# A change to a kernel

A Trainium2 kernel in Tile. Each change is traced through the code before it is run; then its result is given, and at the end why.

## The kernel

This version passes the check below.

~~~python
from collections import defaultdict
from contextlib import ExitStack
from functools import partial
from types import SimpleNamespace
import concourse.bass as bass
import concourse.tile as tile
from concourse import mybir
from concourse._compat import with_exitstack
F32 = mybir.dt.float32
AF = mybir.ActivationFunctionType
ALU = mybir.AluOpType
AX = mybir.AxisListType
PSUM = bass.MemoryType.PSUM
DRAM = bass.MemoryType.DRAM
P = 128
T = 512
DG = 32
SQ = 4
NP = 16
CC = 8
KEEP = 4
LAG = 7
EPS = 1e-5
@with_exitstack
def kernel_body(ctx: ExitStack, tc: tile.TileContext, a: dict, out: bass.AP):
    nc = tc.nc
    x = a["x"]
    B, C, H, W = x.shape
    L = H * W
    NCH = L // T
    DI = a["mlp_w1T"].shape[1]
    NH = DI // P
    NS = (a["x_wT"].shape[1] - a["dt_wT"].shape[0]) // 2
    NG = NS // SQ
    ND = P // DG
    R = a["dt_wT"].shape[0]
    NX = R + 2 * NS
    KC = a["conv_wT"].shape[0]
    HALO = KC - 1
    WF = W // 2 + 1
    NF = a["wg_wT"].shape[1]
    cpool = ctx.enter_context(tc.tile_pool(name="const", bufs=1))
    dpool = ctx.enter_context(tc.tile_pool(name="dram", bufs=1, space=DRAM))
    spool = ctx.enter_context(tc.tile_pool(name="stats", bufs=2))
    opool = ctx.enter_context(tc.tile_pool(name="outs", bufs=2, space=DRAM))
    def const(name, shape, src):
        t = cpool.tile(shape, F32, tag=name, name=name)
        nc.sync.dma_start(out=t, in_=src)
        return t
    def col(name):
        n = a[name].shape[0] // P
        return const(name, [P, n], a[name].rearrange("(j p) -> p j", p=P))
    def first_constants(s):
        s.b1 = col("mlp_b1")
        s.w2 = const("w2", [P, NH, C], a["mlp_w2T"].rearrange("(j p) c -> p j c", p=P))
        s.b2 = col("mlp_b2")
        win = s.win = const("win", [P, 2 * DI], a["in_wT"])
        wck = s.wck = const("wck", [P, KC, DI], a["conv_wT"].partition_broadcast(P))
        s.cb = col("conv_b")
        s.wx = const("wx", [P, NH, NX], a["x_wT"].rearrange("(j p) r -> p j r", p=P))
        s.wdt = const("wdt", [R, DI], a["dt_wT"])
        s.bdt = col("dt_b")
        s.ident = const("ident", [P, P], a["c_ident"])
        alog = const("alog", [P, NH * NG * ND], a["alog_q"])
        dvec = col("D")
        s.sel = const("sel", [P, DG], a["c_sel"])
        for t in range(KC):
            nc.vector.tensor_mul(wck[:, t, :], win[:, 0:DI], wck[:, t, :])
        amat = s.amat = cpool.tile([P, NH * NG * ND], F32, tag="amat", name="amat")
        nc.scalar.activation(amat, alog, AF.Exp)
        nc.vector.tensor_scalar_mul(amat, amat, -1.0)
        s.diag = cpool.tile([P, NH, P], F32, tag="diag", name="diag")
        for j in range(NH):
            nc.vector.tensor_scalar_mul(s.diag[:, j, :], s.ident, dvec[:, j : j + 1])
    def later_constants(s):
        s.wo = const("wo", [P, NH, C], a["out_wT"].rearrange("(j p) c -> p j c", p=P))
        s.gnw = col("gn_w")
        s.gnb = col("gn_b")
        s.g0 = const("g0", [P, P], a["c_g0"])
        s.g1 = const("g1", [P, P], a["c_g1"])
        s.gam = col("gn_gamma")
        s.bet = col("gn_beta")
        s.wagg = const("wagg", [P, 2, C], a["agg_wT"].rearrange("(j p) o -> p j o", p=P))
        s.bagg = col("agg_b")
        s.wwg = const("wwg", [P, NF], a["wg_wT"])
        s.bwg = const("bwg", [P, NF], a["wg_b"].partition_broadcast(P))
        s.resw = const("resw", [P, 1], a["residual_weight"].partition_broadcast(P))
        s.eps = cpool.tile([P, 1], F32, tag="eps", name="eps")
        nc.vector.memset(s.eps, EPS)
        s.ones = cpool.tile([P, P], F32, tag="ones", name="ones")
        nc.vector.memset(s.ones, 1.0)
    def later_products(s, psum):
        weff0 = s.weff0 = cpool.tile([P, C], F32, tag="weff0", name="weff0")
        nc.vector.tensor_scalar_mul(weff0, s.wagg[:, 0, :], s.gam[:, 0:1])
        nc.vector.scalar_tensor_tensor(weff0, s.wagg[:, 1, :], s.gam[:, 1:2], weff0, ALU.mult, ALU.add)
        s.bias0 = cpool.tile([P, 1], F32, tag="bias0", name="bias0")
        pb0 = psum("bias0")
        for j in range(2):
            nc.tensor.matmul(pb0[:, 0:1], s.wagg[:, j, :], s.bet[:, j : j + 1], start=j == 0, stop=j == 1)
        nc.vector.tensor_add(s.bias0, pb0[:, 0:1], s.bagg)
    w1 = const("w1", [P, DI], a["mlp_w1T"])
    wts = [cpool.tile([P, NF], F32, tag=f"wts{b}", name=f"wts{b}") for b in range(B)]
    x1 = [dpool.tile([C, H, W], F32, tag=f"x1_{b}", name=f"x1_{b}") for b in range(B)]
    x1flat = [t.rearrange("c h w -> c (h w)") for t in x1]
    xflat = x.rearrange("b c h w -> b c (h w)")
    stats, outs = {}, {}
    shared = SimpleNamespace(**{k: v for k, v in locals().items() if k not in ("ctx", "tc")})
    block0(tc, shared)
    block1(tc, shared)
def block0(tc, s):
    nc, B, NCH, NH, NS, NG, ND, R, NX, KC, HALO, C, L, NF, DI = (
        s.nc, s.B, s.NCH, s.NH, s.NS, s.NG, s.ND, s.R, s.NX, s.KC, s.HALO, s.C, s.L, s.NF, s.DI,
    )
    NT = T // P
    with ExitStack() as ctx:
        def pool(name, bufs, **kw):
            return ctx.enter_context(tc.tile_pool(name=name, bufs=bufs, **kw))
        p1 = pool("p1", 1)
        p2 = pool("p2", 2)
        hpool = pool("hb", 4)
        tiny = pool("tiny", 2)
        dbc = pool("dbc", 2, space=DRAM)
        psp = pool("psp", 2, space=PSUM)
        psy = pool("psy", 1, space=PSUM)
        pst = pool("pst", 1, space=PSUM)
        psd = pool("psd", 1, space=PSUM)
        def psum(n):
            return psp.tile([P, T], F32, tag="pp", name=f"pp_{n}")
        def turn_bank(n):
            return pst.tile([P, T], F32, tag="pt", name=f"pt_{n}")
        st = {}
        stats, outs = s.stats, s.outs
        def pre(k):
            b, i = divmod(k, NCH)
            d = st[k] = {}
            ps = {}
            def load():
                xt = d["xt"] = p1.tile([P, T], F32, tag="xt", name=f"xt_{k}")
                (nc.sync if k else nc.scalar).dma_start(out=xt, in_=s.xflat[b, :, i * T : (i + 1) * T])
            def h1_mm():
                for j in range(NH):
                    ps["h", j] = psum(f"h1_{k}_{j}")
                    nc.tensor.matmul(ps["h", j], s.w1[:, j * P : (j + 1) * P], d["xt"], start=True, stop=True)
            def h1_act():
                d["h1"] = p1.tile([P, NH, T], F32, tag="hd", name=f"h1_{k}")
                for j in range(NH):
                    nc.scalar.activation(d["h1"][:, j, :], ps["h", j], AF.Relu, bias=s.b1[:, j : j + 1])
            def xm_mm():
                ps["xm"] = psum(f"xm_{k}")
                for j in range(NH):
                    nc.tensor.matmul(ps["xm"], s.w2[:, j, :], d["h1"][:, j, :], start=j == 0, stop=j == NH - 1)
            def xm_act():
                xm = d["xm"] = p2.tile([P, HALO + T], F32, tag="xm", name=f"xm_{k}")
                if i == 0:
                    nc.vector.memset(xm[:, 0:HALO], 0.0)
                else:
                    nc.scalar.copy(xm[:, 0:HALO], st[k - 1]["xm"][:, T : T + HALO])
                nc.scalar.activation(xm[:, HALO:], ps["xm"], AF.Identity, bias=s.b2)
            def z_mm():
                for j in range(NH):
                    ps["z", j] = psum(f"z_{k}_{j}")
                    w = s.win[:, DI + j * P : DI + (j + 1) * P]
                    nc.tensor.matmul(ps["z", j], w, d["xm"][:, HALO:], start=True, stop=True)
            def z_act():
                d["zs"] = p2.tile([P, NH, T], F32, tag="zs", name=f"zs_{k}")
                for j in range(NH):
                    nc.scalar.copy(d["zs"][:, j, :], ps["z", j])
            def cv_mm(j):
                ps["cv", j] = psum(f"cv_{k}_{j}")
                for t in range(KC):
                    w = s.wck[:, t, j * P : (j + 1) * P]
                    nc.tensor.matmul(ps["cv", j], w, d["xm"][:, t : t + T], start=t == 0, stop=t == KC - 1)
            def silu_act():
                u = d["u"] = p2.tile([P, NH, T], F32, tag="u", name=f"u_{k}")
                for j in range(NH):
                    nc.scalar.activation(u[:, j, :], ps["cv", j], AF.Silu, bias=s.cb[:, j : j + 1])
            def z_silu():
                nc.scalar.activation(d["zs"], d["zs"], AF.Silu)
            def xd_mm():
                ps["xd"] = turn_bank(f"xd_{k}")
                for j in range(NH):
                    nc.tensor.matmul(
                        ps["xd"][0:NX, :], s.wx[:, j, :], d["u"][:, j, :], start=j == 0, stop=j == NH - 1
                    )
            def xd_act():
                xd = d["xd"] = p2.tile([NX, T], F32, tag="xd", name=f"xd_{k}")
                nc.scalar.copy(xd, ps["xd"][0:NX, :])
                bc = d["bc"] = dbc.tile([2, NS, T], F32, tag="bc", name=f"bc_{k}")
                nc.sync.dma_start(out=bc.rearrange("q s t -> (q s) t"), in_=xd[R:NX, :])
            def bc_load():
                for q, tag in enumerate("BC"):
                    t = d[tag] = p2.tile([P, NG - 1 + q, T], F32, tag=f"r{tag}", name=f"r{tag}_{k}")
                    rows = d["bc"][q, (1 - q) * SQ :, :].rearrange("(g s) t -> s g t", s=SQ)
                    for m in range(SQ):
                        nc.sync.dma_start(out=t[m * DG : (m + 1) * DG], in_=rows[m].partition_broadcast(DG))
            def dt_mm():
                for j in range(NH):
                    ps["dt", j] = psum(f"dt_{k}_{j}")
                    nc.tensor.matmul(
                        ps["dt", j], s.wdt[:, j * P : (j + 1) * P], d["xd"][0:R, :], start=True, stop=True
                    )
            def dt_act():
                delta = d["delta"] = p1.tile([P, NH, T], F32, tag="hd", name=f"delta_{k}")
                d["dd"] = dbc.tile([2, DI, T], F32, tag="dd", name=f"dd_{k}")
                for j in range(NH):
                    nc.scalar.activation(delta[:, j, :], ps["dt", j], AF.Softplus, bias=s.bdt[:, j : j + 1])
                for j in range(NH):
                    nc.sync.dma_start(out=d["dd"][0, j * P : (j + 1) * P, :], in_=delta[:, j, :])
            def xd_turn():
                ps["xt"] = turned(f"xdt_{k}")
                for t in range(NT):
                    nc.tensor.transpose(ps["xt"][:, t, 0:NX], d["xd"][:, t * P : (t + 1) * P], s.ident[0:NX, 0:NX])
            def xd_turn_act():
                d["xdt"] = p1.tile([P, NT, NX], F32, tag="xdt", name=f"xdt_{k}")
                nc.scalar.copy(d["xdt"], ps["xt"][:, :, 0:NX])
            def du_turn(h):
                ps["dut"] = turned(f"dut_{k}_{h}")
                for t in range(2):
                    for j in range(NH):
                        at = (2 * h + t) * P
                        nc.tensor.transpose(
                            ps["dut"][:, 2 * t + j, :], d["du"][:, j, at : at + P], s.ident
                        )
            def bt_act(h, n0, n1):
                if h == n0 == 0:
                    d["bt"] = p2.tile([P, NT, NH * ND, SQ, DG], F32, tag="bt", name=f"bt_{k}")
                for n in range(n0, n1):
                    t, q = divmod(n, SQ)
                    src = ps["dut"][:, 2 * t : 2 * t + 2, :].rearrange("p j (g d) -> p (j g) d", d=DG)
                    nc.scalar.activation(
                        d["bt"][:, 2 * h + t, :, q, :], src, AF.Copy, scale=d["xdt"][:, 2 * h + t, R + q : R + q + 1]
                    )
            def du_pool(j):
                if j == 0:
                    d["du"] = p1.tile([P, NH, T], F32, tag="du", name=f"du_{k}")
                du = d["du"][:, j, :]
                nc.gpsimd.tensor_tensor(du, d["delta"][:, j, :], d["u"][:, j, :], ALU.mult)
                nc.sync.dma_start(out=d["dd"][1, j * P : (j + 1) * P, :], in_=du)
            def rep_load(j):
                for q, tag in enumerate(("delta", "du")):
                    t = d[tag, j] = p2.tile([P, ND, T], F32, tag=f"r{tag}", name=f"r{tag}_{k}_{j}")
                    rows = d["dd"][q, j * P : (j + 1) * P, :].rearrange("(g d) t -> d g t", d=DG)
                    for m in range(SQ):
                        nc.sync.dma_start(out=t[m * DG : (m + 1) * DG], in_=rows)
            return [
                (-9, "pe", load), (-7, "pe", h1_mm), (-6, "act", h1_act), (-5, "pe", xm_mm), (-4, "act", xm_act),
                (0, "pe", partial(cv_mm, 0)), (1, "pe", partial(cv_mm, 1)), (2, "act", silu_act),
                (NP - 3, "pe", z_mm), (NP - 1, "act", z_act), (NP + 2, "act", z_silu), (3, "pe", xd_mm), (4, "act", xd_act), (5, "pe", dt_mm), (5, "pe", xd_turn),
                (5, "act", bc_load), (6, "act", dt_act), (7, "act", xd_turn_act), (7, "pool", partial(du_pool, 0)),
                (7, "pool", partial(du_pool, 1)), (8, "pe", partial(du_turn, 0)), (9, "act", partial(rep_load, 0)),
                (8, "pool", partial(bt_act, 0, 0, 1)), (9, "act", partial(bt_act, 0, 1, 5)),
                (10, "act", partial(bt_act, 0, 5, 8)), (11, "pe", partial(du_turn, 1)),
                (11, "pool", partial(bt_act, 1, 0, 1)), (12, "act", partial(bt_act, 1, 1, 2)),
                (13, "act", partial(bt_act, 1, 2, 5)), (14, "act", partial(bt_act, 1, 5, 8)),
                (16, "pe", partial(rep_load, 1)),
            ]
        def turned(n):
            return pst.tile([P, NT, P], F32, tag="pt", name=f"pt_{n}")
        def norming(k):
            return k >= NCH and 2 <= k % NCH < 2 + NCH // 2
        def place(r, p):
            return (p - r) % ND
        def by_vector(k, j, r, p):
            if norming(k):
                return p > 1 and (j, r, p) != (1, 2, 2)
            return p > 1 or (k % 2 == 1 and (j, r, p) == (1, 2, 1))
        def dbu(u):
            k, r = divmod(u, NH * NG)
            j, r = divmod(r, NG)
            d = st[k]
            hb = d["hb", j, r] = hpool.tile([P, ND, T], F32, tag="hb", name=f"hb_{k}_{j}_{r}")
            p = 1
            while p < NG:
                m = place(r, p)
                n = min(NG - p, ND - m)
                nc.gpsimd.tensor_tensor(
                    hb[:, p : p + n, :], d["du", j][:, m : m + n, :], d["B"][:, p - 1 : p - 1 + n, :], ALU.mult
                )
                p += n
        def pair(n):
            k, r = divmod(n, NP)
            u, p = divmod(r, ND // 2)
            j, r = divmod(u, NG)
            return k, j, r, 2 * p
        def dbu_turn(n):
            k, j, r, p = pair(n)
            d = st[k]
            if p == 0:
                b = d["b0"] = psd.tile([P, T], F32, tag="b0", name=f"b0_{k}_{j}_{r}")
                for t in range(NT):
                    src = d["bt"][:, t, j * ND + place(r, 0), :, :].rearrange("p s d -> p (s d)")
                    nc.tensor.transpose(b[:, t * P : (t + 1) * P], src, s.ident)
        def exps(n):
            k, j, r, p = pair(n)
            d = st[k]
            d["da", p] = [
                (psd if p + q else p2).tile([P, T], F32, tag=f"da{p + q}", name=f"da{p + q}_{k}_{j}_{r}")
                for q in range(2)
            ]
            for q in range(2):
                m = place(r, p + q)
                c = (j * NG + p + q) * ND + m
                nc.scalar.activation(d["da", p][q], d["delta", j][:, m, :], AF.Exp, scale=s.amat[:, c : c + 1])
        def scans(n):
            k, j, r, p = pair(n)
            d = st[k]
            hb = d["hb", j, r]
            das = d.pop(("da", p))
            dve = [q for q in range(2) if by_vector(k, j, r, p + q)]
            pool = [q for q in range(2) if q not in dve]
            last = d["last", j, r, p] = tiny.tile([P, 2], F32, tag=f"st{j}_{r}_{p}", name=f"st_{k}_{j}_{r}_{p}")
            if pool:
                h = p2.tile([P, 2, T], F32, tag="h", name=f"h_{k}_{j}_{r}_{p}", bufs=3)
            for q in range(2):
                b = hb[:, p + q, :] if p + q else d.pop("b0")
                init = 0.0 if k % NCH == 0 else st[k - 1]["last", j, r, p][:, q : q + 1]
                o = das[q] if q in dve else h[:, q, :]
                nc.vector.tensor_tensor_scan(o, das[q], b, init, ALU.mult, ALU.add)
            for q in dve:
                nc.vector.tensor_tensor(hb[:, p + q, :], das[q], d["C"][:, p + q, :], ALU.mult)
                nc.scalar.copy(last[:, q : q + 1], das[q][:, T - 1 : T])
            if pool:
                q = slice(pool[0], pool[-1] + 1)
                ps = slice(p + pool[0], p + pool[-1] + 1)
                nc.gpsimd.tensor_tensor(hb[:, ps, :], h[:, q, :], d["C"][:, ps, :], ALU.mult)
                todo[n + 1, "late"].append(partial(nc.scalar.copy, last[:, q], h[:, q, T - 1]))
        def sums(u):
            k, r = divmod(u, NH * NG)
            j, r = divmod(r, NG)
            d = st[k]
            if r == 0:
                y = d["y", j] = psy.tile([P, T], F32, tag="y", name=f"y_{k}_{j}")
                nc.tensor.matmul(y, s.diag[:, j, :], d["u"][:, j, :], start=True, stop=False)
            y = d["y", j]
            for p in range(ND):
                m = place(r, p)
                nc.tensor.matmul(
                    y[m * DG : (m + 1) * DG, :], s.sel, d["hb", j, r][:, p, :], start=False, stop=r == NG - 1
                )
        def post(k):
            b, i = divmod(k, NCH)
            d = st[k]
            def gate(j):
                nc.vector.tensor_mul(d["zs"][:, j, :], d["zs"][:, j, :], d["y", j])
            def o_mm():
                d["po"] = psum(f"o_{k}")
                for j in range(NH):
                    nc.tensor.matmul(d["po"], s.wo[:, j, :], d["zs"][:, j, :], start=j == 0, stop=j == NH - 1)
            def o_act():
                if i == 0:
                    stats[b] = s.spool.tile([P, NCH, 6], F32, tag="stats", name=f"stats_{b}")
                    outs[b] = s.opool.tile([C, L], F32, tag="ob", name=f"ob_{b}")
                d["o"] = p2.tile([P, T], F32, tag="o", name=f"o_{k}", bufs=3)
                nc.scalar.copy(d["o"], d["po"])
                nc.sync.dma_start(out=outs[b][:, i * T : (i + 1) * T], in_=d["o"])
            def o_stats():
                nc.vector.bn_stats(stats[b][:, i, :], d["o"])
                st.pop(k - 1, None)
            return [
                (26, "dve", partial(gate, 0)), (34, "dve", partial(gate, 1)), (36, "pe", o_mm), (37, "act", o_act),
                (50, "dve", o_stats),
            ]
        n_chunks = B * NCH
        todo = defaultdict(list)
        for k in range(n_chunks):
            for at, phase, f in pre(k) + post(k):
                todo[at + (k - 1) * NP, phase].append(f)
        todo[min(n for n, _ in todo), "end"].append(partial(s.first_constants, s))
        todo[4, "end"].append(partial(s.later_constants, s))
        todo[8, "end"].append(partial(s.later_products, s, psum))
        io = SimpleNamespace(big=p2, bufs=3, small=p1, psum=psum)
        def norm(i):
            c = (2 + i // 2) * NP
            return c - 3 + i % 2, c + 2, c + 3
        def agg(i):
            c = (2 + NCH // 2 + i // 2) * NP
            if c < NCH * NP:
                return c + 4, c + 7, c + 8, None
            c = i * NP
            return c + 9, c + 15, c + 15, turn_bank
        for b in range(B - 1):
            for at, phase, f in finish(s, io, b, NP + 7, norm, agg):
                todo[at + (b + 1) * NCH * NP, phase].append(f)
        for n in range(n_chunks * NP):
            todo[n - 1, "exps"].append(partial(exps, n))
            todo[n - 1, "turn"].append(partial(dbu_turn, n))
            todo[n, "scans"].append(partial(scans, n))
            if n % 2 == 0:
                todo[n - 2, "dbu"].append(partial(dbu, n // 2))
            else:
                todo[n + 2, "sums"].append(partial(sums, n // 2))
        slots = [n for n, _ in todo]
        with tc.manual_schedule():
            for n in range(min(slots), max(slots) + 1):
                for phase in ("turn", "sums", "pe", "exps", "late", "act", "pool", "dbu", "gate", "scans", "dve", "end"):
                    for f in todo[n, phase]:
                        f()
def group_norm(s, io, b, mat, which, stat, at, then):
    nc = s.nc
    g = {}
    def small(n, m=1):
        g[n] = io.small.tile([P, m], F32, tag=n, name=f"{n}_{which}_{b}")
        return g[n]
    def aggregate():
        nc.vector.bn_aggr(small("mv", 2), stat().rearrange("p n q -> p (n q)"))
    def mean_mm():
        ps = g["ps"] = io.psum(f"gm_{which}_{b}")
        nc.tensor.matmul(ps[:, 0:1], getattr(s, mat), g["mv"][:, 0:1], start=True, stop=True)
    def spread_act():
        mv = g["mv"]
        nc.scalar.copy(small("mean"), g["ps"][:, 0:1])
        q = small("q")
        nc.scalar.activation(q, mv[:, 0:1], AF.Square, scale=-1.0, bias=g["mean"])
        nc.scalar.activation(q, q, AF.Identity, bias=mv[:, 1:2])
    def var_mm():
        ps = g["ps"] = io.psum(f"gv_{which}_{b}")
        nc.tensor.matmul(ps[:, 0:1], getattr(s, mat), g["q"], start=True, stop=True)
    def root_act():
        nc.scalar.activation(small("rstd"), g["ps"][:, 0:1], AF.Sqrt, bias=s.eps)
    def invert():
        nc.vector.reciprocal(g["rstd"], g["rstd"])
        then(g["mean"], g["rstd"])
    return [
        (at, "dve", aggregate), (at, "end", mean_mm), (at + 1, "act", spread_act), (at + 3, "pe", var_mm),
        (at + 3, "act", root_act), (at + 3, "dve", invert),
    ]
def finish(s, io, b, first, norm, agg, add="dve"):
    nc, NCH, C, L, NF = s.nc, s.NCH, s.C, s.L, s.NF
    stats, outs = s.stats, s.outs
    g = {}
    def start(mean, rstd):
        for n in ("scale", "bias"):
            g[n] = io.small.tile([P, 1], F32, tag=n, name=f"{n}_{b}")
        nc.scalar.activation(g["scale"], s.gnw, AF.Identity, scale=rstd)
        nc.scalar.activation(g["bias"], mean, AF.Identity, scale=g["scale"])
        nc.scalar.activation(g["bias"], g["bias"], AF.Identity, scale=-1.0, bias=s.gnb)
        g["stat"] = io.small.tile([P, NCH, 6], F32, tag="stats1", name=f"stats1_{b}")
    def norm_load(i):
        xr = g["x", i] = io.big.tile([P, T], F32, tag="xr", name=f"xr_{b}_{i}")
        o = g["o", i] = io.big.tile([P, T], F32, tag="o", name=f"of_{b}_{i}", bufs=io.bufs)
        nc.sync.dma_start(out=xr, in_=s.xflat[b, :, i * T : (i + 1) * T])
        nc.sync.dma_start(out=o, in_=outs[b][:, i * T : (i + 1) * T])
    def norm_act(i):
        g["n", i] = io.psum(f"n_{b}_{i}")
        nc.scalar.activation(g["n", i], g["o", i], AF.Silu, bias=g["bias"], scale=g["scale"])
    def norm_dve(i):
        o = g["o", i]
        nc.vector.tensor_add(o, g.pop(("n", i)), g.pop(("x", i)))
        nc.sync.dma_start(out=s.x1flat[b][:, i * T : (i + 1) * T], in_=o)
    def norm_stats(i):
        nc.vector.bn_stats(g["stat"][:, i, :], g.pop(("o", i)))
    def middle(mean, rstd):
        g["mean"] = mean
        g["weff"] = io.small.tile([P, C], F32, tag="weff", name=f"weff_{b}")
        nc.scalar.activation(g["weff"], s.weff0, AF.Identity, scale=rstd)
        g["acc"] = io.small.tile([P, NCH], F32, tag="acc", name=f"acc_{b}")
    def bias_mm():
        g["ps"] = io.psum(f"bv_{b}")
        nc.tensor.matmul(g["ps"][:, 0:1], g["weff"], g["mean"], start=True, stop=True)
    def bias_act():
        g["bv"] = io.small.tile([P, 1], F32, tag="bv", name=f"bv_{b}")
        nc.scalar.activation(g["bv"], g["ps"][:, 0:1], AF.Identity, scale=-1.0, bias=s.bias0)
    def agg_load(i):
        x1 = g["x1", i] = io.big.tile([P, T], F32, tag="xr", name=f"x1_{b}_{i}")
        nc.sync.dma_start(out=x1, in_=s.x1flat[b][:, i * T : (i + 1) * T])
    def agg_mm(i, home):
        ps = g["pa", i] = (home or io.psum)(f"agg_{b}_{i}")
        nc.tensor.matmul(ps, g["weff"], g.pop(("x1", i)), start=True, stop=True)
    def agg_act(i):
        ps = g.pop(("pa", i))
        nc.scalar.activation(ps, ps, AF.Relu, bias=g["bv"], accum_out=g["acc"][:, i : i + 1])
    def pool_dve():
        g["pooled"] = io.small.tile([P, 1], F32, tag="pooled", name=f"pooled_{b}")
        nc.vector.reduce_sum(g["pooled"], g["acc"], axis=AX.X)
    def pool_act():
        g["pbc"] = io.small.tile([P, P], F32, tag="pbc", name=f"pbc_{b}")
        nc.scalar.activation(g["pbc"], s.ones, AF.Identity, scale=g["pooled"])
    def logits_mm():
        g["ps"] = io.psum(f"lg_{b}")
        nc.tensor.matmul(g["ps"][:, 0:NF], g["pbc"], s.wwg, start=True, stop=True)
    def logits_dve():
        lg = g["lg"] = io.small.tile([P, NF], F32, tag="lg", name=f"lg_{b}")
        mx = g["mx"] = io.small.tile([P, 1], F32, tag="mx", name=f"mx_{b}")
        nc.vector.scalar_tensor_tensor(lg, g["ps"][:, 0:NF], 1.0 / L, s.bwg, ALU.mult, ALU.add)
        nc.vector.reduce_max(mx, lg, axis=AX.X)
    def softmax_act():
        mx, lg = g["mx"], g["lg"]
        nc.scalar.mul(mx, mx, -1.0)
        total = g["total"] = io.small.tile([P, 1], F32, tag="total", name=f"total_{b}")
        nc.scalar.activation(lg, lg, AF.Exp, bias=mx, accum_out=total)
    def softmax_dve():
        nc.vector.reciprocal(g["total"], g["total"])
    def weights_act():
        nc.scalar.activation(s.wts[b], g["lg"], AF.Identity, scale=g["total"])
    todo = group_norm(s, io, b, "g0", 0, lambda: stats[b], first, start)
    for i in range(NCH):
        at = norm(i)
        todo += [
            (at[0], "pe", partial(norm_load, i)), (at[1], "act", partial(norm_act, i)),
            (at[2], add, partial(norm_dve, i)), (at[2], "end", partial(norm_stats, i)),
        ]
    c = at[2] + 5
    todo += group_norm(s, io, b, "g1", 1, lambda: g["stat"], c, middle)
    todo += [(c + 4, "pe", bias_mm), (c + 4, "act", bias_act)]
    for i in range(NCH):
        at = agg(i)
        todo += [
            (at[0], "dve", partial(agg_load, i)), (at[1], "pe", partial(agg_mm, i, at[3])),
            (at[2], "act", partial(agg_act, i)),
        ]
    c = at[2] + 1
    return todo + [
        (c, "dve", pool_dve), (c + 1, "act", pool_act), (c + 4, "pe", logits_mm), (c + 4, "dve", logits_dve),
        (c + 5, "act", softmax_act), (c + 6, "dve", softmax_dve), (c + 7, "act", weights_act),
    ]
def block1(tc, s):
    nc, B, C, H, W, WF, NF, NCH = s.nc, s.B, s.C, s.H, s.W, s.WF, s.NF, s.NCH
    HH = H // 2
    filt = s.a["filt_w"].rearrange("f c h w q -> h f c (w q)")
    with ExitStack() as ctx:
        def pool(name, bufs, **kw):
            return ctx.enter_context(tc.tile_pool(name=name, bufs=bufs, **kw))
        p1 = pool("fc", 1)
        p2 = pool("f2", 2)
        psa = pool("psa", 1, space=PSUM)
        psx = pool("psx", 2, space=PSUM)
        psr = pool("psr", 1, space=PSUM)
        psz = pool("psz", 2, space=PSUM)
        pso = pool("pso", 1, space=PSUM)
        psf = pool("psf", 1, space=PSUM)
        def const(name, shape):
            t = p1.tile(shape, F32, tag=name, name=name)
            nc.sync.dma_start(out=t, in_=s.a[name])
            return t
        fh = const("c_fh", [H, 2 * WF])
        fwr = const("c_fwr", [W, 2 * WF])
        fwi = const("c_fwi", [W, 2 * WF])
        ihc = const("c_ihc", [H, H])
        ihs = const("c_ihs", [H, H])
        iw = const("c_iw", [W, W])
        sign = const("c_sign", [W, 2 * HH]).rearrange("w (o r k) -> w o r k", o=1, r=2)
        small = pool("small", 1)
        io = SimpleNamespace(
            big=pool("big", 4), bufs=4, small=small, psum=lambda n: psf.tile([P, T], F32, tag="pf", name=f"pf_{n}")
        )
        def norm(i):
            t = 9 + 3 * (i // 2) + i % 2
            return t - 3, t, t + 1
        t1 = norm(NCH - 1)[2] + 14
        todo = defaultdict(list)
        steps = finish(s, io, B - 1, 0, norm, lambda i: (t1 + i - 3, t1 + i, t1 + i, None), "add")
        for at, phase, f in steps:
            todo[at, phase].append(f)
        spare = max(at for at, _ in todo) // 3 + 2
        groups = list(range(0, C, CC))
        wait = groups[: -(-spare // (B - 1))]
        rest = groups[len(wait) :]
        kept, late = wait[-KEEP + 1 :], wait[: -KEEP + 1]
        units = [(c0, b) for c0 in wait for b in range(B - 1)] + [(c0, B - 1) for c0 in kept]
        for n, c0 in enumerate(rest):
            units += [(c0, b) for b in range(B)]
            for c1 in late[n * len(late) // len(rest) : (n + 1) * len(late) // len(rest)]:
                units.append((c1, B - 1))
        N = len(units)
        u = [SimpleNamespace() for _ in units]
        spans = []
        for n, (c0, b) in enumerate(units):
            ft = next((x for x in spans if x.c0 == c0 and (n - x.last == 1 or (c0 in kept and b == B - 1))), None)
            if ft is None:
                ft = SimpleNamespace(c0=c0, first=n)
                spans.append(ft)
            ft.last = n
            u[n].ft = ft
        loads = defaultdict(list)
        for k, ft in enumerate(spans):
            at = ft.first - 4
            if k >= KEEP:
                at = max(at, spans[k - KEEP].last)
            loads[max(at, 0)].append(ft)
        def load_filter(ft):
            ft.t = p2.tile([H, NF, CC, 2 * WF], F32, tag="ft", name=f"ft_{ft.first}", bufs=KEEP)
            for f in range(NF):
                nc.sync.dma_start(out=ft.t[:, f], in_=filt[:, f, ft.c0 : ft.c0 + CC, :])
        def load(n):
            if n < N:
                c0, b = units[n]
                u[n].xt = p2.tile([H, CC, W], F32, tag="xt1", name=f"xt1_{n}", bufs=6)
                nc.sync.dma_start(out=u[n].xt, in_=s.x1[b][c0 : c0 + CC].rearrange("c h w -> h c w"))
        def term(n, f):
            if 0 <= n < N:
                tag, bufs = ("term", 3) if f else ("wb", 2)
                t = p2.tile([H, CC, 2 * WF], F32, tag=tag, name=f"{tag}_{n}_{f}", bufs=bufs)
                nc.scalar.activation(t, u[n].ft.t[:, f], AF.Copy, scale=s.wts[units[n][1]][0:H, f : f + 1])
                u[n].terms = [t] if f == 0 else u[n].terms + [t]
        def mix(n, f):
            if 0 <= n < N:
                wb = u[n].terms[0]
                nc.gpsimd.tensor_tensor(wb, wb, u[n].terms[f], ALU.add)
        blocks = [(0, 3), (3, 3), (6, 2)]
        v = [SimpleNamespace() for _ in range(3 * N)]
        def block(f):
            def at(t):
                if 0 <= t < 3 * N:
                    f(v[t], t // 3, *blocks[t % 3])
            return at
        def images(tile_):
            return tile_.rearrange("p c r k -> p c (r k)")
        @block
        def over_h(e, n, m, k):
            e.pa = psa.tile([W, 3, 2, WF], F32, tag="pa", name=f"pa_{n}_{m}")
            for q in range(k):
                nc.tensor.matmul(images(e.pa)[:, q], u[n].xt[:, m + q, :], fh, start=True, stop=True)
            e.sa = p2.tile([W, 3, 2, H], F32, tag="sa", name=f"sa_{n}_{m}")
            nc.scalar.copy(e.sa[:, 0:k, :, 0:HH], e.pa[:, 0:k, :, 0:HH])
        @block
        def conjugates(e, n, m, k):
            o = e.sa[:, 0:k, :, HH:]
            nc.vector.tensor_tensor(o, e.pa[:, 0:k, :, 1:], sign.to_broadcast([W, k, 2, HH]), ALU.mult)
        @block
        def over_w(e, n, m, k):
            e.px = psx.tile([H, 3, 2, WF], F32, tag="px", name=f"px_{n}_{m}")
            for q in range(k):
                nc.tensor.matmul(images(e.px)[:, q], e.sa[:, q, 0, :], fwr, start=True, stop=False)
                nc.tensor.matmul(images(e.px)[:, q], e.sa[:, q, 1, :], fwi, start=False, stop=True)
            e.xs = p2.tile([H, 2, 3, WF], F32, tag="xs", name=f"xs_{n}_{m}")
            nc.scalar.activation(e.xs[:, 1, 0:k], e.px[:, 0:k, 1], AF.Copy, scale=2.0)
            nc.scalar.activation(e.xs[:, 0, 0:k], e.px[:, 0:k, 0], AF.Square)
            nc.scalar.activation(e.px[:, 0:k, 1], e.px[:, 0:k, 1], AF.Square)
        @block
        def products(e, n, m, k):
            sq = psr.tile([H, 2, 3, WF], F32, tag="sq", name=f"sq_{n}_{m}")
            nc.vector.tensor_tensor(sq[:, 1, 0:k], e.px[:, 0:k, 0], e.xs[:, 1, 0:k], ALU.mult)
            nc.vector.tensor_tensor(sq[:, 0, 0:k], e.xs[:, 0, 0:k], e.px[:, 0:k, 1], ALU.subtract)
            if m == 0:
                u[n].p = [p2.tile([H, 2, CC, WF], F32, tag=f"pr{q}", name=f"pr{q}_{n}") for q in range(2)]
            wv = u[n].terms[0].rearrange("h c (k q) -> h q c k", q=2)
            for q in range(2):
                w = wv[:, q : q + 1, m : m + k, :].to_broadcast([H, 2, k, WF])
                nc.vector.tensor_tensor(u[n].p[q][:, :, m : m + k, :], sq[:, :, 0:k], w, ALU.mult)
        def sums(n):
            if 0 <= n < N:
                y1, y2 = u[n].y = [p2.tile([H, CC, W], F32, tag=f"y{q}", name=f"y{q}_{n}") for q in range(2)]
                pr, pi = u[n].p
                nc.gpsimd.tensor_tensor(y1[:, :, 0:WF], pr[:, 0], pi[:, 1], ALU.subtract)
                nc.gpsimd.tensor_tensor(y2[:, :, 0:WF], pi[:, 0], pr[:, 1], ALU.add)
        def copies(n):
            if 0 <= n < N:
                y1, y2 = u[n].y
                nc.scalar.activation(y2[:, :, WF:], y1[:, :, 1 : WF - 1], AF.Copy, scale=-1.0)
                nc.scalar.copy(y1[:, :, WF:], y2[:, :, 1 : WF - 1])
        @block
        def back_h(e, n, m, k):
            y1, y2 = u[n].y
            e.pz = psz.tile([W, 3, H], F32, tag="pz", name=f"pz_{n}_{m}")
            for q in range(k):
                nc.tensor.matmul(e.pz[:, q, :], y1[:, m + q, :], ihc, start=True, stop=False)
                nc.tensor.matmul(e.pz[:, q, :], y2[:, m + q, :], ihs, start=False, stop=True)
        @block
        def evict(e, n, m, k):
            e.sz = p2.tile([W, 3, H], F32, tag="sz", name=f"sz_{n}_{m}")
            nc.vector.tensor_copy(e.sz[:, 0:k], e.pz[:, 0:k])
        @block
        def back_w(e, n, m, k):
            e.po = pso.tile([H, 3, W], F32, tag="po", name=f"po_{n}_{m}")
            for q in range(k):
                nc.tensor.matmul(e.po[:, q, :], e.sz[:, q, :], iw, start=True, stop=True)
        @block
        def residual(e, n, m, k):
            if m == 0:
                u[n].ot = p2.tile([H, CC, W], F32, tag="ot", name=f"ot_{n}")
            o, xt = u[n].ot[:, m : m + k], u[n].xt[:, m : m + k]
            nc.vector.scalar_tensor_tensor(o, xt, s.resw[0:H], e.po[:, 0:k], ALU.mult, ALU.add)
            if m + k == CC:
                c0, b = units[n]
                nc.sync.dma_start(out=s.out[b, c0 : c0 + CC].rearrange("c h w -> h c w"), in_=u[n].ot)
        with tc.manual_schedule():
            load(0)
            for t in range(3 * N + LAG + 3):
                n, i = divmod(t, 3)
                if i == 0:
                    for ft in loads[n]:
                        load_filter(ft)
                    load(n + 1)
                    if n == 0:
                        for f in range(NF):
                            term(0, f)
                            if f:
                                mix(0, f)
                over_h(t)
                evict(t - LAG - 1)
                residual(t - LAG - 2)
                conjugates(t)
                products(t - 2)
                for f in todo[t, "add"]:
                    f()
                over_w(t - 1)
                back_h(t - LAG)
                back_w(t - LAG - 1)
                if i == 0:
                    if n:
                        term(n, 3)
                        mix(n, 2)
                    copies(n - 2)
                elif i == 1:
                    term(n + 1, 0)
                    term(n + 1, 1)
                    if n:
                        mix(n, 3)
                else:
                    term(n + 1, 2)
                    sums(n - 1)
                    mix(n + 1, 1)
                for phase in ("pe", "act", "dve", "end"):
                    for f in todo[t, phase]:
                        f()
def _layout(inputs):
    import numpy as np
    v = {k: np.asarray(x) for k, x in inputs.items()}
    p0 = {k[len("L0_conv_"):]: x for k, x in v.items() if k.startswith("L0_conv_")}
    p1 = {k[len("L1_conv_"):]: x for k, x in v.items() if k.startswith("L1_conv_")}
    _, C, H, W = v["x"].shape
    out = {
        "x": v["x"],
        "mlp_w1T": p0["mlp_w1"].T,
        "mlp_w2T": p0["mlp_w2"].T,
        "in_wT": p0["in_proj_w"].T,
        "conv_wT": p0["conv_w"][:, 0, :].T,
        "alog_q": p0["A_log"].reshape(2, 4, 32, 4, 4).transpose(4, 2, 0, 3, 1).reshape(128, 32),
        "x_wT": p0["x_proj_w"].T,
        "dt_wT": p0["dt_proj_w"].T,
        "dt_b": p0["dt_proj_b"],
        "out_wT": p0["out_proj_w"].T,
        "agg_wT": p1["agg_w"].T,
        "wg_wT": p1["wg_w"].T,
        "residual_weight": p1["residual_weight"].reshape(1),
    }
    for k in ("mlp_b1", "mlp_b2", "conv_b", "D", "gn_w", "gn_b"):
        out[k] = p0[k]
    for k in ("gn_gamma", "gn_beta", "agg_b", "wg_b", "filt_w"):
        out[k] = p1[k]
    def groups(n):
        g = np.arange(C) // (C // n)
        return (g[:, None] == g[None, :]) * (n / C)
    def angle(n, rows, cols):
        return 2 * np.pi * ((np.asarray(rows)[:, None] * np.asarray(cols)[None, :]) % n) / n
    h, w, k = np.arange(H), np.arange(W), np.arange(W // 2 + 1)
    ah, aw, ai = angle(H, h, h), angle(W, w, k), angle(W, k, w)
    half = np.concatenate([h[: H // 2 + 1], H + h[: H // 2 + 1]])
    rows = np.concatenate([h[: H // 2], h[: H // 2 - 1 : -1]])
    out["filt_w"] = out["filt_w"][:, :, rows]
    twice = np.where((k == 0) | (k == W // 2), 1.0, 2.0)[:, None]
    consts = {
        "c_ident": np.eye(C),
        "c_sel": np.tile(np.eye(32), (4, 1)),
        "c_g0": groups(4),
        "c_g1": groups(16),
        "c_fh": np.concatenate([np.cos(ah), -np.sin(ah)], 1)[:, half] / np.sqrt(H),
        "c_fwr": np.concatenate([np.cos(aw), -np.sin(aw)], 1) / np.sqrt(W),
        "c_fwi": np.concatenate([np.sin(aw), np.cos(aw)], 1) / np.sqrt(W),
        "c_ihc": np.cos(ah)[rows] / np.sqrt(H),
        "c_ihs": -np.sin(ah)[rows] / np.sqrt(H),
        "c_sign": np.tile(np.repeat([1.0, -1.0], H // 2), (W, 1)),
        "c_iw": np.concatenate([twice * np.cos(ai), -2.0 * np.sin(ai[1:-1])], 0) / np.sqrt(W),
    }
    out |= {k: np.asarray(x, np.float32) for k, x in consts.items()}
    return {k: np.ascontiguousarray(x) for k, x in out.items()}
def kernel(**inputs):
    import numpy as _np
    import concourse.bacc as _bacc
    from concourse.bass_utils import run_bass_kernel_spmd as _run
    nc = _bacc.Bacc("TRN2", target_bir_lowering=False, num_devices=1)
    arrays, args = {}, {}
    for name, v in _layout(inputs).items():
        arrays[f"in_{name}"] = v
        args[name] = nc.dram_tensor(f"in_{name}", v.shape, mybir.dt.from_np(v.dtype), kind="ExternalInput").ap()
    shape = arrays["in_x"].shape
    out = nc.dram_tensor("out_0", shape, F32, kind="ExternalOutput").ap()
    with tile.TileContext(nc) as tc:
        kernel_body(tc, args, out)
    r = _run(nc, [arrays], core_ids=[0])
    return _np.asarray(r.results[0]["out_0"])
~~~

## The check

Each version is built for the chip and then run in the instruction-level simulator with its race detector on. The run must end, and the outputs must be finite and agree with the reference within bounds. A version can fail by a data race, a semaphore race, a deadlock, NaN or inf, wrong values, a read of memory that it has not written, or a refusal by the build. The simulator fills memory that was never written with NaN and refuses most reads of bytes that still belong to an earlier tile. Tile gives a tile its slot at its first write; tiles of one tag take their slots in the order in which the code first writes them, while other ready work may be reordered; a deadlock over slots is found when the kernel is built.

## Change 1, to the kernel above

~~~diff
--- before.py
+++ after.py
@@ -85,6 +85,13 @@
         s.wwg = const("wwg", [P, NF], a["wg_wT"])
         s.bwg = const("bwg", [P, NF], a["wg_b"].partition_broadcast(P))
         s.resw = const("resw", [P, 1], a["residual_weight"].partition_broadcast(P))
+        s.fh = const("c_fh", [H, 2 * WF], a["c_fh"])
+        s.fwr = const("c_fwr", [W, 2 * WF], a["c_fwr"])
+        s.fwi = const("c_fwi", [W, 2 * WF], a["c_fwi"])
+        s.ihc = const("c_ihc", [H, H], a["c_ihc"])
+        s.ihs = const("c_ihs", [H, H], a["c_ihs"])
+        s.iw = const("c_iw", [W, W], a["c_iw"])
+        s.sign = const("c_sign", [W, H], a["c_sign"])
         s.eps = cpool.tile([P, 1], F32, tag="eps", name="eps")
         nc.vector.memset(s.eps, EPS)
         s.ones = cpool.tile([P, P], F32, tag="ones", name="ones")
@@ -520,7 +527,6 @@
     with ExitStack() as ctx:
         def pool(name, bufs, **kw):
             return ctx.enter_context(tc.tile_pool(name=name, bufs=bufs, **kw))
-        p1 = pool("fc", 1)
         p2 = pool("f2", 2)
         psa = pool("psa", 1, space=PSUM)
         psx = pool("psx", 2, space=PSUM)
@@ -528,17 +534,8 @@
         psz = pool("psz", 2, space=PSUM)
         pso = pool("pso", 1, space=PSUM)
         psf = pool("psf", 1, space=PSUM)
-        def const(name, shape):
-            t = p1.tile(shape, F32, tag=name, name=name)
-            nc.sync.dma_start(out=t, in_=s.a[name])
-            return t
-        fh = const("c_fh", [H, 2 * WF])
-        fwr = const("c_fwr", [W, 2 * WF])
-        fwi = const("c_fwi", [W, 2 * WF])
-        ihc = const("c_ihc", [H, H])
-        ihs = const("c_ihs", [H, H])
-        iw = const("c_iw", [W, W])
-        sign = const("c_sign", [W, 2 * HH]).rearrange("w (o r k) -> w o r k", o=1, r=2)
+        fh, fwr, fwi, ihc, ihs, iw = s.fh, s.fwr, s.fwi, s.ihc, s.ihs, s.iw
+        sign = s.sign.rearrange("w (o r k) -> w o r k", o=1, r=2)
         small = pool("small", 1)
         io = SimpleNamespace(
             big=pool("big", 4), bufs=4, small=small, psum=lambda n: psf.tile([P, T], F32, tag="pf", name=f"pf_{n}")
@@ -573,10 +570,10 @@
             u[n].ft = ft
         loads = defaultdict(list)
         for k, ft in enumerate(spans):
-            at = ft.first - 4
+            at = max(ft.first - 4, min(k, 1))
             if k >= KEEP:
                 at = max(at, spans[k - KEEP].last)
-            loads[max(at, 0)].append(ft)
+            loads[at].append(ft)
         def load_filter(ft):
             ft.t = p2.tile([H, NF, CC, 2 * WF], F32, tag="ft", name=f"ft_{ft.first}", bufs=KEEP)
             for f in range(NF):
@@ -681,12 +678,12 @@
                     for ft in loads[n]:
                         load_filter(ft)
                     load(n + 1)
-                    if n == 0:
-                        for f in range(NF):
-                            term(0, f)
-                            if f:
-                                mix(0, f)
                 over_h(t)
+                if t == 0:
+                    for f in range(NF):
+                        term(0, f)
+                        if f:
+                            mix(0, f)
                 evict(t - LAG - 1)
                 residual(t - LAG - 2)
                 conjugates(t)
~~~

### Trace

1. Hunks in order.
- `later_constants` gains seven `const(...)` tiles in `cpool`, each with its own tag and bufs=1: `c_fh`, `c_fwr`, `c_fwi`, `c_ihc`, `c_ihs`, `c_iw`, `c_sign`. The DMAs go on sync at slot 4 "end".
- `block1` drops pool `fc`.
- `block1` drops its local `const` and takes the tiles from `s`. `sign` is the same bytes, viewed as [W,1,2,HH].
- `loads`: every filter span but the first moves to unit 1 or later.
- The `term(0, f)` / `mix(0, f)` group moves from before `over_h(0)` to after it.

2. Names and shapes. `H`, `W`, `WF` and `a` are locals of `kernel_body`, so the closure sees them. `later_constants(s)` runs in block0's loop through `todo[4, "end"]`, before `block1` reads `s.fh`. `c_sign` is [W, H] in `_layout` through `np.tile(np.repeat([1.0, -1.0], H // 2), (W, 1))`, and `2 * HH` is H. The old pool used the same shapes. Every tile is written in full by its DMA, and the names refer to the right bytes.

3. Filter spans. `finish` is called for B-1 in block1, and `wait` gives B-1 consecutive units per group. The first span has first=0, k=0: `max(-4, min(0, 1))` is 0. The second has k=1 and first=B-1; `term(n + 1, 0)` first needs it in unit B-2. Is it loaded before that? It is loaded at `max(B-5, 1)`, in the i==0 branch. For B=4 that is unit 1, and the use is in unit 2. For k=2, first=6, at=2; k=3, first=9, at=5. From k=4 the bound `spans[k - KEEP].last` is unchanged. No index is negative, so dropping `max(at, 0)` loses nothing.

4. How large is B? The `units` list must cover every group for b=B-1. For NCH=32 the last `norm` gives 56, `t1`=70, the last agg is 101 and the last step 109, so `spare`=109//3+2=38. With C/CC=16 groups, B=2 or 3 would leave `rest` empty and drop the `late` units. B=4 gives 13 waiting and 3 remaining. B=4 is therefore consistent with step 3.

5. The moved term/mix group. `over_h(0)` reads `u[0].xt` and `fh`, and writes `pa` and `sa`. `term(0, f)` reads `u[0].ft.t` and `s.wts[0]`, and writes `wb` and `term`. First reader of `wb` outside the group: `products(t - 2)` at t=2. The four mix and term writes are complete in program order at t=0. The `term` tag has three slots for f=1..3, each freed by its own mix. No cycle arises. `conjugates(0)` still follows `over_h(0)`.

6. Lifetime. `cpool` is entered in `kernel_body`, so it is live together with all block0 pools. The old `fc` pool existed only after block0's pools closed. Does block0 still fit? A sum is needed. Sizes from the code: NH=2, ND=4, NG=4, NS=16 (from the `alog_q` reshape), DI=256, KC=4 and NF=4; R=8 is taken as C/16, so NX=40. The blocks (0,3),(3,3),(6,2) in `pa` of [W,3,2,WF] fill 390 of 512 floats at WF=65, and a fourth image would give 520. That choice points to W=128, and H=128 is taken with it, so NCH=32. The input shape itself is not printed.

7. `cpool` before the change, in bytes per partition: w1 1024, w2 1024, win 2048, wck 4096, wx 320, wdt 1024, ident 512, alog 128, sel 128, amat 128, diag 1024, wo 1024, g0+g1 1024, wagg 1024, ones 512, weff0 512. That makes 15552. Fifteen small columns and four `wts`, padded to 32 each, add 608: 16160. `stats` is 768 x 2 = 1536. Running total 17696.

8. `p1`: xt 2048, hd 4096, xdt 640, du 4096, stats1 768, weff 512, acc 128, pbc 512, and eleven small tiles 352. Sum 13152; running total 30848.

9. `p2`: xm 2080x2=4160, zs 8192, u 8192, xd 4096, rB 6144x2=12288, rC 16384, bt 16384x2=32768, rdelta 16384, rdu 16384, da0 4096, h 4096x3=12288, o 2048x3=6144, xr 4096. Sum 145472; running total 176320. `hpool` 8192x4=32768 gives 209088. `tiny` has 16 tags x 2 x 32=1024, which gives 210112.

10. Limit: the Trainium skill's SBUF page gives 224 KiB active less 16 KiB descriptor scratch, about 208 KiB or 212992 bytes. The passing kernel leaves 212992-210112=2880 bytes, which agrees with its having built.

11. Added: `c_fh`, `c_fwr`, `c_fwi` have 130 floats, 520 bytes, padded to 544 each: 1632. `c_ihc`, `c_ihs`, `c_iw`, `c_sign` are 512 each: 2048. Sum 3680. New block0 total 213792, which is 800 over. Can anything shrink it? No block0 pool was reduced, and bufs=1 tags in `cpool` each hold their own slot for the whole kernel. The number of partitions does not matter, since the bytes are reserved on all of them.

12. Sensitivity. With H=W=64 the stats tiles and the added matrices would shrink and the sum would fit near 210 KB, but three images per bank would then be an odd choice. Without 32-byte padding, the small tiles would give back about 1.5 KB and the sum would fit. The stated padding stands against that.

13. Block1 space: ft 66560, xt1 24576, term 12480, wb 8320, sa 6144, xs 3136, pr 16640, y 16384, sz 3072, ot 8192, big 16384, small 2272, `cpool` with the new tiles 19840, stats 1536. That is about 205.5 KB, under the limit. Only block0 is over.

14. Weighing. The ordering edits close: filters are loaded before their terms, and `wb` is complete before `products`. The finding is space: seven constants hoisted into the kernel-long pool need 3680 bytes where block0 leaves about 2880. The build would meet that before anything runs. The doubt is the unprinted H and W and the thin 800-byte excess. The forecast is a refusal for lack of SBUF space.

Verdict before the run: the build refuses it (chance of passing: 20 in 100).

### Result

The version was refused by the build.

~~~text
ValueError: Not enough space for pool "tiny" with 1 kb per partition, max_allocated=0 in MemoryType.SB. There was 0.0625 kb per partition left
  Pool allocated at kernel.py:124
  line 776, in kernel: kernel_body(tc, args, out)
~~~

## Trying a fix

Step 11 found the shortage in block0. The message puts it at pool "tiny": 1 kb needed, 0.0625 kb left, so 960 bytes are missing. `win[:, 0:DI]` is dead once `wck` is scaled; letting its 1024 bytes share the slot of `wo` supplies them.

~~~diff
--- before.py
+++ after.py
@@ -55,5 +55,7 @@
         s.w2 = const("w2", [P, NH, C], a["mlp_w2T"].rearrange("(j p) c -> p j c", p=P))
         s.b2 = col("mlp_b2")
-        win = s.win = const("win", [P, 2 * DI], a["in_wT"])
+        winx = cpool.tile([P, DI], F32, tag="wo", name="winx")
+        nc.sync.dma_start(out=winx, in_=a["in_wT"][:, 0:DI])
+        s.win = const("win", [P, DI], a["in_wT"][:, DI : 2 * DI])
         wck = s.wck = const("wck", [P, KC, DI], a["conv_wT"].partition_broadcast(P))
         s.cb = col("conv_b")
@@ -66,5 +68,5 @@
         s.sel = const("sel", [P, DG], a["c_sel"])
         for t in range(KC):
-            nc.vector.tensor_mul(wck[:, t, :], win[:, 0:DI], wck[:, t, :])
+            nc.vector.tensor_mul(wck[:, t, :], winx, wck[:, t, :])
         amat = s.amat = cpool.tile([P, NH * NG * ND], F32, tag="amat", name="amat")
         nc.scalar.activation(amat, alog, AF.Exp)
@@ -167,5 +169,5 @@
                 for j in range(NH):
                     ps["z", j] = psum(f"z_{k}_{j}")
-                    w = s.win[:, DI + j * P : DI + (j + 1) * P]
+                    w = s.win[:, j * P : (j + 1) * P]
                     nc.tensor.matmul(ps["z", j], w, d["xm"][:, HALO:], start=True, stop=True)
             def z_act():
~~~

`win` shrinks from 2048 to 1024 bytes, and `winx` adds none because `wo` has the same size. Before `tiny` 1088 bytes remain, so 64 are left after it. The `wo` load at slot 4 waits only for the `wck` products issued earlier, so no cycle forms. All seven hoisted constants stay. The margin is thin, and block1, never run, could hide a second fault. Chance of passing: 86 in 100.

The patched version passed the check.

The run confirms that the patched kernel now builds and passes, with all seven hoisted constants still in `cpool`; the patched version was not run on a chip. The patch cures the fault. It adds one wait: the DMA into `wo` must wait until the products for `wck` have read `winx`. The filter and `term`/`mix` hunks passed with the rest and were not tested alone.

## Why change 1 failed

The deciding rule is that all pools open together must fit. The limit comes from the Trainium skill's SBUF page, 224 KiB less 16 KiB of descriptor scratch; Tile pads each SBUF tile to a multiple of 32 bytes per partition. Before the change, block1's pool `fc` opened only after block0's pools had closed, so the seven constants never counted beside `p1`, `p2` and `hb`.

On a chip. The build refuses this version, so no program exists and nothing reaches a chip.

The trace in hindsight. The forecast was right, by the true cause: steps 6 to 11 decided it.

Step 6 has "R=8 is taken as C/16, so NX=40". With NX=40 and B=4 the trace's own sizes would leave 224 bytes before `tiny`, not 64, so some inferred size is off, or the limit is not exactly 212992. The message does not settle which. R=16, NX=48 comes within 32 bytes; with it "wx 320" in step 7 would be 384, and "xdt 640" in step 8 would be 768.

The margins that follow are false, by the message's 64 bytes: step 10's "2880 bytes" is 2720, and step 11's "800 over" is 960 over. Step 14 repeats the 2880 and the 800. If the limit is exactly 212992, step 9's 210112 should be 210272 and step 11's 213792 should be 213952.

Two smaller slips did not decide anything. Step 1 says that every filter span but the first moves to unit 1 or later; with B=4 only the second moves, from unit 0 to unit 1, since the later ones were already there. Step 5 counts "four mix and term writes", but the group makes four `term` writes and three `mix` writes.

H, W, B and R were guesses from unprinted shapes. The message supports H = W = 128, and its 1 kb for `tiny` settles step 12's padding doubt.

To carry over. When constants move from a pool opened late into one that lives through the whole kernel, add up in padded bytes every pool open in the earlier block. A bufs=1 tile with its own tag there costs its full size on all partitions.
